# A change to a kernel

A Trainium2 kernel in Tile. Each change is traced through the code before it is run; then its result is given, and at the end why.

## The inputs

From the reference program:

~~~python
kernel_name = 'mk_conv_preact_d2_conv_nchw256_329d81'
~~~

The reference program's inputs, by name, type and shape:

~~~text
x: float32 [4, 256, 48, 48]
L0_conv_conv_w: float32 [256, 256, 3, 3]
L0_conv_conv_b: float32 [256]
L0_conv_bn_gamma: float32 [256]
L0_conv_bn_beta: float32 [256]
L0_conv_bn_mean: float32 [256]
L0_conv_bn_var: float32 [256]
L0_conv_qkv_w: float32 [768, 256]
L0_conv_qkv_b: float32 [768]
L0_conv_proj_w: float32 [256, 256]
L0_conv_proj_b: float32 [256]
L1_conv_W_cat: float32 [45, 256, 3, 3]
L1_conv_W_scale: float32 [256, 1536, 1, 1]
L1_conv_gamma: float32 [256]
L1_conv_beta: float32 [256]
~~~

## The kernel

This version passes the check below. Parts that the changes do not touch are left out, as marked.

~~~python
from contextlib import ExitStack
import concourse.bass as bass
import concourse.tile as tile
from concourse import mybir
from concourse.masks import make_identity
from concourse._compat import with_exitstack
F32 = mybir.dt.float32
AF = mybir.ActivationFunctionType
ALU = mybir.AluOpType
AX = mybir.AxisListType
PSUM = bass.MemoryType.PSUM
B, C, HH, WW = 4, 256, 48, 48
N = HH * WW
P = 128
NH = C // P
HEADS = 8
D = C // HEADS
QS = float(D) ** -0.5
R = 8
CH = R * WW
NCK = N // CH
NT = N // P
TPC = CH // P
GSIZE = C // 32
DILATIONS = (1, 6, 12, 24, 36)
NG = 9 * len(DILATIONS)
EPS = 1e-5
PADW = WW + 2
QC = 512
SAFE = 60.0
DIRECT = (5, 11)
CONV_B, BN_G, BN_B, BN_M, BN_V, Q_B, K_B, PROJ_B, G1, B1 = range(10)
NVEC = 10
@with_exitstack
def conv_preact_kernel(
# ... lines 36 to 42 left out
    proj_w: bass.AP,
    cat_w: bass.AP,
    scale_w: bass.AP,
    out: bass.AP,
):
    nc = tc.nc
    const = ctx.enter_context(tc.tile_pool(name="const", bufs=1))
    small = ctx.enter_context(tc.tile_pool(name="small", bufs=2))
    vec = const.tile([P, NVEC, NH], F32, tag="vec", name="vec")
    nc.gpsimd.dma_start(out=vec, in_=vecs)
    ident = const.tile([P, P], F32, tag="ident", name="ident")
    make_identity(nc, ident)
    gsum = const.tile([P, P // GSIZE], F32, tag="gsum", name="gsum")
    nc.vector.tensor_reduce(
        gsum, ident.rearrange("p (g k) -> p g k", k=GSIZE), AX.X, ALU.add
    )
    gmat = const.tile([P, P], F32, tag="gmat", name="gmat")
    nc.vector.tensor_scalar(
        gmat.rearrange("p (g k) -> p g k", k=GSIZE),
        gsum.unsqueeze(2).to_broadcast([P, P // GSIZE, GSIZE]),
        1.0 / GSIZE,
        None,
        ALU.mult,
    )
    def rstd_of(dst, var):
        nc.vector.tensor_scalar(dst, var, EPS, None, ALU.add)
        nc.scalar.activation(dst, dst, AF.Sqrt)
        nc.vector.reciprocal(dst, dst)
    def group_stats(t, psum_tile, pool, tag):
        st = pool.tile([P, NH, NCK, 6], F32, tag="gn_st", name=f"gn_st_{tag}")
        mv = pool.tile([P, NH, 2], F32, tag="gn_mv", name=f"gn_mv_{tag}")
        for h in range(NH):
            for c in range(NCK):
                nc.vector.bn_stats(st[:, h, c, :], t[:, h, c * CH : (c + 1) * CH])
            nc.vector.bn_aggr(mv[:, h, :], st[:, h].rearrange("p c s -> p (c s)"))
        return group_norm_of(mv, psum_tile, pool, tag)
    def group_norm_of(mv, psum_tile, pool, tag):
        mean = pool.tile([P, NH], F32, tag="gn_mean", name=f"gn_mean_{tag}")
        rstd = pool.tile([P, NH], F32, tag="gn_rstd", name=f"gn_rstd_{tag}")
        pm = psum_tile()
        nc.tensor.matmul(pm[:, :NH], gmat, mv[:, :, 0], start=True, stop=True)
        nc.vector.tensor_copy(mean, pm[:, :NH])
        d2 = pool.tile([P, NH], F32, tag="gn_d2", name=f"gn_d2_{tag}")
        nc.vector.tensor_tensor(d2, mv[:, :, 0], mean, ALU.subtract)
        nc.vector.tensor_tensor(d2, d2, d2, ALU.mult)
        nc.vector.tensor_tensor(d2, d2, mv[:, :, 1], ALU.add)
        pv = psum_tile()
        nc.tensor.matmul(pv[:, :NH], gmat, d2, start=True, stop=True)
        rstd_of(rstd, pv[:, :NH])
        return mean, rstd
    def normalized(pool, tag, name, t, mean, rstd):
        gn = pool.tile([P, NH, PADW * PADW], F32, tag=tag, name=name)
        gn = gn.rearrange("p h (r w) -> p h r w", w=PADW)
        nc.gpsimd.memset(gn[:, :, 0, :], 0.0)
        nc.gpsimd.memset(gn[:, :, PADW - 1, :], 0.0)
        nc.gpsimd.memset(gn[:, :, 1 : PADW - 1, 0], 0.0)
        nc.gpsimd.memset(gn[:, :, 1 : PADW - 1, PADW - 1], 0.0)
        for h in range(NH):
            nc.vector.tensor_scalar(
                gn[:, h, 1 : 1 + HH, 1 : 1 + WW],
                t[:, h, :].rearrange("p (r w) -> p r w", w=WW),
                mean[:, h : h + 1],
                rstd[:, h : h + 1],
                ALU.subtract,
                ALU.mult,
            )
        return gn
    def window(gn, h, r0, dy, dx):
        return gn[:, h, 1 + r0 + dy : 1 + r0 + dy + R, 1 + dx : 1 + dx + WW]
    def conv_norm(pool, tag):
        bn_s = pool.tile([P, NH], F32, tag="bn_s", name=f"bn_s_{tag}")
        bn_t = pool.tile([P, NH], F32, tag="bn_t", name=f"bn_t_{tag}")
        rstd_of(bn_s, vec[:, BN_V, :])
        nc.vector.tensor_tensor(bn_s, bn_s, vec[:, BN_G, :], ALU.mult)
        nc.vector.tensor_tensor(bn_t, vec[:, CONV_B, :], vec[:, BN_M, :], ALU.subtract)
        nc.vector.tensor_tensor(bn_t, bn_t, bn_s, ALU.mult)
        nc.vector.tensor_tensor(bn_t, bn_t, vec[:, BN_B, :], ALU.add)
        return bn_s, bn_t
    def batch_norm_of(yst, pool, tag):
        ymv = pool.tile([P, NH, 2], F32, tag="ymv", name=f"ymv_{tag}")
        ysc = pool.tile([P, NH], F32, tag="ysc", name=f"ysc_{tag}")
        ysh = pool.tile([P, NH], F32, tag="ysh", name=f"ysh_{tag}")
        for o in range(NH):
            nc.vector.bn_aggr(ymv[:, o, :], yst[:, o].rearrange("p c s -> p (c s)"))
        rstd_of(ysc, ymv[:, :, 1])
        nc.vector.tensor_tensor(ysc, ysc, vec[:, G1, :], ALU.mult)
        nc.vector.tensor_tensor(ysh, ymv[:, :, 0], ysc, ALU.mult)
        nc.vector.tensor_tensor(ysh, vec[:, B1, :], ysh, ALU.subtract)
        return ysc, ysh
    def general():
        x1_d = tc.dram_tile([B, P, NH, N], F32, name="g_x1")
        y_d = tc.dram_tile([B, P, NH, N], F32, name="g_y")
        st_d = tc.dram_tile([B, P, NH, NCK, 6], F32, name="g_st")
        with tc.tile_pool(name="g_x", bufs=1) as g_x, tc.tile_pool(
            name="g_s", bufs=2
        ) as g_s, tc.For_i(0, B, 1) as b:
            xt = g_x.tile([P, NH, N], F32, tag="gx", name="gx")
# ... lines 140 to 150 left out
            with tc.tile_pool(name="g_y", bufs=1) as g_y:
                yt = g_y.tile([P, NH, N], F32, tag="gy", name="gy")
                st = g_y.tile([P, NH, NCK, 6], F32, tag="gst", name="gst")
# ... lines 154 to 160 left out
        with tc.tile_pool(name="g_f", bufs=1) as g_f:
            st = g_f.tile([P, B, NH, NCK, 6], F32, tag="gst", name="gst_all")
            for b in range(B):
                nc.sync.dma_start(out=st[:, b], in_=st_d[b])
            sta = g_f.tile([P, NH, B * NCK, 6], F32, tag="gsta", name="gsta")
# ... lines 166 to 168 left out
            for b in range(B):
                yt = g_f.tile([P, NH, N], F32, tag="gy", name=f"gyf_{b}")
                xt = g_f.tile([P, NH, N], F32, tag="gx", name=f"gxf_{b}")
# ... lines 172 to 183 left out
    def general_layer0(xt, g_s):
        with tc.tile_pool(name="g_w0", bufs=1) as w0, tc.tile_pool(
            name="g_act0", bufs=1
        ) as act0, tc.tile_pool(name="g_work0", bufs=2) as work0, tc.tile_pool(
            name="g_ps_s", bufs=3, space=PSUM
        ) as ps_s, tc.tile_pool(name="g_ps_a", bufs=1, space=PSUM) as ps_a:
            wc = w0.tile([P, NH, 9, C], F32, tag="wc", name="g_wc")
            wqkv = w0.tile([P, NH, 3, C], F32, tag="wqkv", name="g_wqkv")
            wp = w0.tile([P, NH, C], F32, tag="wp", name="g_wp")
            vb = w0.tile([P, C], F32, tag="vb", name="g_vb")
# ... lines 194 to 197 left out
            ones = w0.tile([P, D], F32, tag="ones", name="g_ones")
            nc.vector.memset(ones, 1.0)
            neg = w0.tile([P, P], F32, tag="neg", name="g_neg")
            nc.vector.memset(neg, -1.0)
            bn_s, bn_t = conv_norm(w0, "g")
            def ps2(name):
                return ps_s.tile([P, 2, 512], F32, tag="s", name=name)
            mean, rstd = group_stats(xt, lambda: ps2("g_ps_st")[:, 0, :], g_s, "g0")
            gn = normalized(act0, "a", "g_gn", xt, mean, rstd)
            hid = act0.tile([P, NH, N], F32, tag="h", name="g_hid")
# ... lines 208 to 223 left out
            q = act0.tile([P, NH, PADW * PADW], F32, tag="a", name="g_q")
            k_ = act0.tile([P, NH, N], F32, tag="k", name="g_k")
            vT = act0.tile([P, NT, C], F32, tag="v", name="g_vT")
# ... lines 227 to 256 left out
            ao = act0.tile([P, NH, N], F32, tag="h", name="g_ao")
            for g in range(NH):
                for c in range(NCK):
                    cols = slice(c * CH, (c + 1) * CH)
                    mxp = work0.tile([P, TPC, 4, NCK], F32, tag="mxp", name=f"g_mxp_{g}_{c}")
                    mx = work0.tile([P, TPC, 4], F32, tag="mx", name=f"g_mx_{g}_{c}")
# ... lines 263 to 281 left out
                    mxb = work0.tile([P, TPC, P], F32, tag="mxb", name=f"g_mxb_{g}_{c}")
# ... lines 283 to 291 left out
                    mrow = work0.tile([P, CH], F32, tag="mrow", name=f"g_mrow_{g}_{c}")
                    nc.vector.tensor_copy(mrow, pt[:, 0, :CH])
                    num = ps_a.tile([P, 512], F32, tag="num", name=f"g_num_{g}_{c}")
                    den = ps_a.tile([P, 512], F32, tag="den", name=f"g_den_{g}_{c}")
                    for m in range(NT):
                        ps = []
                        for pair in range(2):
# ... lines 299 to 316 left out
                            p = work0.tile(
# ... lines 318 to 332 left out
                    rden = work0.tile([P, CH], F32, tag="rden", name=f"g_rden_{g}_{c}")
# ... lines 334 to 352 left out
    def general_layer1(xt, yt, st, g_s):
        with tc.tile_pool(name="g_w1", bufs=1) as w1, tc.tile_pool(
            name="g_work1", bufs=2
        ) as work1, tc.tile_pool(name="g_ps_1", bufs=1, space=PSUM) as ps_1:
            wcat = w1.tile([P, NH, 9, NG], F32, tag="wcat", name="g_wcat")
            wsc = w1.tile([P, (1 + len(DILATIONS)) * NH, C], F32, tag="wsc", name="g_wsc")
            nc.sync.dma_start(out=wcat, in_=cat_w)
            nc.sync.dma_start(out=wsc, in_=scale_w)
            def misc(name):
                return ps_1.tile([P, 512], F32, tag="misc", name=name, bufs=2)
# ... lines 363 to 365 left out
            for c in range(NCK):
# ... lines 367 to 377 left out
                lg = work1.tile([NG, CH], F32, tag="lw", name=f"g_lg_{c}")
# ... lines 379 to 385 left out
                mx = work1.tile([P, nb], F32, tag="mx1", name=f"g_mx1_{c}")
                nc.vector.tensor_reduce(mx, lt, AX.X, ALU.max)
                e = work1.tile([P, nb, 9], F32, tag="e1", name=f"g_e1_{c}")
# ... lines 389 to 392 left out
                sm = work1.tile([P, nb], F32, tag="sm1", name=f"g_sm1_{c}")
# ... lines 394 to 404 left out
                w = work1.tile([NG, CH], F32, tag="lw", name=f"g_w_{c}")
                nc.scalar.copy(w, pw[:NG, :CH])
                wv = w.rearrange("p (r w) -> p r w", w=WW)
                py = ps_1.tile([P, 2, 512], F32, tag="y", name=f"g_py_{c}")
                def mix(n, rhs):
                    for o in range(NH):
                        for i in range(NH):
                            nc.tensor.matmul(
                                py[:, o, :CH],
                                wsc[:, n * NH + i, o * P : (o + 1) * P],
                                rhs(i),
                                start=(n == 0 and i == 0),
                                stop=(n == len(DILATIONS) and i == NH - 1),
                            )
                mix(0, lambda i: window(gn, i, c * R, 0, 0))
                for n, d in enumerate(DILATIONS):
                    cat = work1.tile([P, NH, CH], F32, tag="cat", name=f"g_cat_{c}_{n}")
# ... lines 422 to 425 left out
                    for sy, sx in taps:
# ... lines 427 to 434 left out
                        pb = ps_1.tile([P, 512], F32, tag="w", name=f"g_wb_{c}_{k}", bufs=2)
# ... lines 436 to 452 left out
                        prod = work1.tile([P, NH, CH], F32, tag="prod", name=f"g_prod_{c}_{k}")
# ... lines 454 to 461 left out
    hsum = const.tile([P, P // D], F32, tag="hsum", name="hsum")
    nc.vector.tensor_reduce(hsum, ident.rearrange("p (g k) -> p g k", k=D), AX.X, ALU.add)
    hmat = const.tile([P, P], F32, tag="hmat", name="hmat")
# ... lines 465 to 468 left out
    bound = const.tile([P, B, NH], F32, tag="bound", name="bound")
    x1_d = tc.dram_tile([B, P, NH, N], F32, name="x1_d")
    with tc.tile_pool(name="w0", bufs=1) as w0, tc.tile_pool(
        name="act0", bufs=1
    ) as act0, tc.tile_pool(name="work0", bufs=2) as work0, tc.tile_pool(
        name="ps_s", bufs=3, space=PSUM
    ) as ps_s, tc.tile_pool(
        name="ps_a", bufs=1, space=PSUM
    ) as ps_a, tc.manual_schedule():
        def load_x(b):
            t = act0.tile([P, NH, N], F32, tag="x", name=f"x_{b}")
            for h in range(NH):
                nc.sync.dma_start(
                    out=t[:, h, :],
                    in_=x[b, h * P : (h + 1) * P].rearrange("c r w -> c (r w)"),
                )
            return t
        xt = load_x(0)
        wc = w0.tile([P, NH, 9, C], F32, tag="wc", name="wc")
        wqkv = w0.tile([P, NH, 3, C], F32, tag="wqkv", name="wqkv")
        wp = w0.tile([P, NH, C], F32, tag="wp", name="wp")
        vb = w0.tile([P, C], F32, tag="vb", name="vb")
# ... lines 491 to 495 left out
        ones = w0.tile([P, D], F32, tag="ones", name="ones")
        nc.gpsimd.memset(ones, 1.0)
        bn_s, bn_t = conv_norm(w0, "f")
        def ps2(name):
            return ps_s.tile([P, 2, 512], F32, tag="s", name=name)
        def ps_den(name):
            return ps_a.tile([P, 512], F32, tag="den", name=name)
        def qkv_of(b, gn):
            hid = act0.tile([P, NH, N], F32, tag="h", name=f"hid_{b}")
# ... lines 505 to 520 left out
            q = act0.tile([P, NH, PADW * PADW], F32, tag="a", name=f"q_{b}")
            k_ = act0.tile([P, NH, N], F32, tag="k", name=f"k_{b}")
            vT = act0.tile([P, NT, C], F32, tag="v", name=f"vT_{b}")
# ... lines 524 to 558 left out
        def bound_of(b, q, k_):
            qm = small.tile([P, NH], F32, tag="qm", name=f"qm_{b}")
            km = small.tile([P, NH], F32, tag="km", name=f"km_{b}")
# ... lines 562 to 571 left out
        def attention(b, q, k_, vT, spare):
            ao = act0.tile([P, NH, N], F32, tag="h", name=f"ao_{b}")
            units = [(g, q0) for q0 in range(0, N, QC) for g in range(NH)]
            heads = [slice(j * D, (j + 1) * D) for j in range(4)]
            def scores(u, m):
# ... lines 577 to 588 left out
                for pair in range(2):
                    p = work0.tile(
# ... lines 591 to 596 left out
            def weigh(u, m, ps):
                g, q0 = units[u]
                n = min(QC, N - q0)
                if m == 0:
                    state[u] = dict(
                        num=ps_a.tile([P, 512], F32, tag="num", name=f"num_{b}_{u}"),
                        acc=work0.tile([P, 4, QC], F32, tag="acc", name=f"acc_{b}_{u}"),
# ... lines 604 to 617 left out
                elif m == 0:
                    st["first"] = ps
                else:
                    for pair in range(2):
                        a = st["acc"][:, 2 * pair : 2 * pair + 2, :n]
                        other = st["first"][pair][:, :, :n] if m == 1 else a
                        nc.vector.tensor_tensor(a, other, ps[pair][:, :, :n], ALU.add)
                if m == NT - 1:
                    st["out"] = work0.tile([P, QC], F32, tag="out", name=f"no_{b}_{u}")
                    nc.vector.tensor_copy(st["out"][:, :n], st["num"][:, :n])
            def sums(u, rhs, start, stop):
                for j, r in enumerate(heads):
                    nc.tensor.matmul(state[u]["den"][r, : rhs[j].shape[1]], ones, rhs[j],
                                     start=start, stop=stop)
            def close(u):
                g, q0 = units[u]
                n = min(QC, N - q0)
                st = state.pop(u)
                state[u] = st
                sums(u, [st["acc"][:, j, :n] for j in range(4)], False, True)
                state.pop(u)
                t = work0.tile([P, QC], F32, tag="rden", name=f"rt_{b}_{u}")
                nc.vector.transpose(t[:, :n], st["den"][:, :n])
                rc = work0.tile([P, QC // D], F32, tag="rc", name=f"rc_{b}_{u}")
                nc.vector.reciprocal(
                    rc[:, : n // D], t[:, :n].rearrange("p (k d) -> p k d", d=D)[:, :, 0]
                )
                nc.vector.transpose(
                    t[:, :n].rearrange("p (k d) -> p k d", d=D),
                    rc[:, : n // D].unsqueeze(2).to_broadcast([P, n // D, D]),
                )
                nc.vector.tensor_tensor(
                    ao[:, g, q0 : q0 + n], st["out"][:, :n], t[:, :n], ALU.mult
                )
            steps = [(u, m) for u in range(len(units)) for m in range(NT)]
            prev = None
            for i, (u, m) in enumerate(steps):
                ps = scores(u, m)
                if prev is not None:
                    weigh(*steps[i - 1], prev)
                prev = ps
                if m == 2 and u:
                    close(u - 1)
                if m > 4 and u > 1 and spare:
                    spare.pop(0)()
            weigh(*steps[-1], prev)
            close(len(units) - 1)
            return ao
        def project(b, ao):
            for c in range(NCK):
                cols = slice(c * CH, (c + 1) * CH)
                xr = work0.tile([P, NH, CH], F32, tag="xr", name=f"xr_{b}_{c}")
                nc.sync.dma_start(
                    out=xr,
                    in_=x[b, :, c * R : (c + 1) * R].rearrange("(h p) r w -> p h (r w)", p=P),
                )
                pp = ps2(f"pp_{b}_{c}")
                for o in range(NH):
                    for g in range(NH):
                        nc.tensor.matmul(
                            pp[:, o, :CH],
                            wp[:, g, o * P : (o + 1) * P],
                            ao[:, g, cols],
                            start=(g == 0),
                            stop=(g == NH - 1),
                        )
                    nc.vector.scalar_tensor_tensor(
                        out=xr[:, o, :], in0=pp[:, o, :CH],
                        scalar=vec[:, PROJ_B, o : o + 1], in1=xr[:, o, :],
                        op0=ALU.add, op1=ALU.add,
                    )
                nc.sync.dma_start(out=x1_d[b, :, :, cols], in_=xr)
        class Stats:
            def __init__(self, b, t):
                self.b, self.t = b, t
                self.st = small.tile([P, NH, NCK, 6], F32, tag="st0", name=f"st0_{b}")
                self.mv = small.tile([P, NH, 2], F32, tag="mv0", name=f"mv0_{b}")
            def pieces(self):
                def part(h, c):
                    nc.vector.bn_stats(self.st[:, h, c, :], self.t[:, h, c * CH : (c + 1) * CH])
                def whole(h):
                    nc.vector.bn_aggr(self.mv[:, h, :], self.st[:, h].rearrange("p c s -> p (c s)"))
                return [lambda h=h, c=c: part(h, c) for h in range(NH) for c in range(NCK)] + [
                    lambda h=h: whole(h) for h in range(NH)
                ]
            def finish(self):
                return group_norm_of(self.mv, lambda: ps_den(f"ps_st_{self.b}"), small, f"f0_{self.b}")
        stats = Stats(0, xt)
        for piece in stats.pieces():
            piece()
        for b in range(B):
            mean, rstd = stats.finish()
            gn = normalized(act0, "a", f"gn_{b}", xt, mean, rstd)
            spare = []
            if b + 1 < B:
                xt = load_x(b + 1)
                stats = Stats(b + 1, xt)
                spare = stats.pieces()
            q, k_, vT = qkv_of(b, gn)
            bound_of(b, q, k_)
            ao = attention(b, q, k_, vT, spare)
            project(b, ao)
    with tc.tile_pool(name="w1", bufs=1) as w1, tc.tile_pool(
        name="act1", bufs=1
    ) as act1, tc.tile_pool(name="work1", bufs=2) as work1, tc.tile_pool(
        name="ps_w", bufs=3, space=PSUM
    ) as ps_w, tc.tile_pool(name="ps_1", bufs=1, space=PSUM) as ps_1:
        wcat = w1.tile([P, NH, 9, NG], F32, tag="wcat", name="wcat")
        wsc = w1.tile([P, (1 + len(DILATIONS)) * NH, C], F32, tag="wsc", name="wsc")
        nc.sync.dma_start(out=wcat, in_=cat_w)
        xs = []
        for b in range(B):
            t = act1.tile([P, NH, N], F32, tag=f"x{b}", name=f"x1_{b}")
            nc.sync.dma_start(out=t, in_=x1_d[b])
            xs.append(t)
        nc.gpsimd.dma_start(out=wsc, in_=scale_w)
        ys = [act1.tile([P, NH, N], F32, tag=f"y{b}", name=f"y{b}") for b in range(B)]
        yst = act1.tile([P, NH, B * NCK, 6], F32, tag="yst", name="yst")
        def misc(name):
            return ps_1.tile([P, 512], F32, tag="misc", name=name)
        for b in range(B):
            mean, rstd = group_stats(xs[b], lambda: misc(f"ps_st1_{b}"), small, f"f1_{b}")
            gn = normalized(act1, "gn", f"gn1_{b}", xs[b], mean, rstd)
            def guidance(c):
                pg = misc(f"pg_{b}_{c}")
                for i in range(NH):
                    for k in range(9):
                        nc.tensor.matmul(
                            pg[:NG, :CH],
                            wcat[:, i, k, :],
                            window(gn, i, c * R, k // 3 - 1, k % 3 - 1),
                            start=(i == 0 and k == 0),
                            stop=(i == NH - 1 and k == 8),
                        )
                lg = work1.tile([NG, CH], F32, tag="lw", name=f"lg_{b}_{c}")
                nc.scalar.copy(lg, pg[:NG, :CH])
                return lg
            def taps_softmax(c, lg):
                nb = TPC * len(DILATIONS)
                pt = misc(f"pt1_{b}_{c}")
                for t in range(TPC):
                    nc.tensor.transpose(
                        pt[:, t * NG : (t + 1) * NG],
                        lg[:, t * P : (t + 1) * P],
                        ident[:NG, :NG],
                    )
                lt = pt[:, : TPC * NG].rearrange("p (n k) -> p n k", k=9)
                mx = small.tile([P, nb], F32, tag="mx1", name=f"mx1_{b}_{c}")
                nc.vector.tensor_reduce(mx, lt, AX.X, ALU.max)
                e = small.tile([P, nb, 9], F32, tag="e1", name=f"e1_{b}_{c}")
                nc.vector.tensor_tensor(
                    e, lt, mx.unsqueeze(2).to_broadcast([P, nb, 9]), ALU.subtract
                )
                nc.scalar.activation(e, e, AF.Exp)
                sm = small.tile([P, nb], F32, tag="sm1", name=f"sm1_{b}_{c}")
                nc.vector.tensor_reduce(sm, e, AX.X, ALU.add)
                nc.vector.reciprocal(sm, sm)
                nc.vector.tensor_tensor(
                    e, e, sm.unsqueeze(2).to_broadcast([P, nb, 9]), ALU.mult
                )
                pw = misc(f"pw_{b}_{c}")
                ef = e.rearrange("p n k -> p (n k)")
                for t in range(TPC):
                    nc.tensor.transpose(
                        pw[:NG, t * P : (t + 1) * P],
                        ef[:, t * NG : (t + 1) * NG],
                        ident,
                    )
                w = work1.tile([NG, CH], F32, tag="lw", name=f"w_{b}_{c}")
                nc.scalar.copy(w, pw[:NG, :CH])
                return w
            def branch(c, n, w):
                d = DILATIONS[n]
                on_pool = n % 2 == 0
                eng = nc.gpsimd if on_pool else nc.vector
                cat = work1.tile([P, NH, CH], F32, tag="cat", name=f"cat_{b}_{c}_{n}")
                if on_pool:
                    acc = cat
                else:
                    acc = ps_1.tile([P, 2, 512], F32, tag="acc", name=f"acc_{b}_{c}_{n}")
                accv = acc[:, :, :CH].rearrange("p h (r w) -> p h r w", w=WW)
                wv = w.rearrange("p (r w) -> p r w", w=WW)
                taps = [(0, 0)] + [
                    (sy, sx) for sy in (-1, 0, 1) for sx in (-1, 0, 1) if sy or sx
                ]
                for sy, sx in taps:
                    oy, ox = sy * d, sx * d
                    y0, y1 = max(c * R, -oy), min(c * R + R, HH - oy)
                    x0, x1 = max(0, -ox), min(WW, WW - ox)
                    if y0 >= y1 or x0 >= x1:
                        continue
                    k = 9 * n + 3 * (sy + 1) + sx + 1
                    nr, ncol = y1 - y0, x1 - x0
                    l0, l1 = y0 - c * R, y1 - c * R
                    pw = ps_w.tile([P, 512], F32, tag="w", name=f"wb_{b}_{c}_{k}")
                    nc.tensor.matmul(
                        pw[:, : nr * ncol],
                        ident[:NG, k : k + 1].to_broadcast([NG, P]),
                        wv[:, l0:l1, x0:x1],
                        start=True,
                        stop=True,
                    )
                    wb = (
                        pw[:, : nr * ncol]
                        .rearrange("p (r w) -> p r w", w=ncol)
                        .unsqueeze(1)
                        .to_broadcast([P, NH, nr, ncol])
                    )
                    src = gn[:, :, 1 + y0 + oy : 1 + y1 + oy, 1 + x0 + ox : 1 + x1 + ox]
                    if k % 9 == 4:
                        nc.vector.tensor_tensor(accv, wb, src, ALU.mult)
                        continue
                    prod = work1.tile(
                        [P, NH, CH], F32, tag="prod", name=f"prod_{b}_{c}_{k}", bufs=3
                    )
                    pv = prod[:, :, : nr * ncol].rearrange("p h (r w) -> p h r w", w=ncol)
                    nc.vector.tensor_tensor(pv, wb, src, ALU.mult)
                    dst = accv[:, :, l0:l1, x0:x1]
                    eng.tensor_tensor(dst, dst, pv, ALU.add)
                if not on_pool:
                    nc.scalar.copy(cat, acc[:, :, :CH])
                return cat
            def mix(py, n, rhs):
                for o in range(NH):
                    for i in range(NH):
                        nc.tensor.matmul(
                            py[:, o, :CH],
                            wsc[:, n * NH + i, o * P : (o + 1) * P],
                            rhs(i),
                            start=(n == 0 and i == 0),
                            stop=(n == len(DILATIONS) and i == NH - 1),
                        )
            w = taps_softmax(0, guidance(0))
            for c in range(NCK):
                lg = guidance(c + 1) if c + 1 < NCK else None
                py = ps_1.tile([P, 2, 512], F32, tag="y", name=f"py_{b}_{c}")
                mix(py, 0, lambda i: window(gn, i, c * R, 0, 0))
                prev = None
                w_next = None
                for n in range(len(DILATIONS)):
                    cat = branch(c, n, w)
                    if prev is not None:
                        mix(py, n, lambda i: prev[:, i, :])
                    prev = cat
                    if n == 2 and lg is not None:
                        w_next = taps_softmax(c + 1, lg)
                mix(py, len(DILATIONS), lambda i: prev[:, i, :])
                cols = slice(c * CH, (c + 1) * CH)
                nc.scalar.copy(ys[b][:, :, cols], py[:, :, :CH])
                for o in range(NH):
                    nc.vector.bn_stats(yst[:, o, b * NCK + c, :], ys[b][:, o, cols])
                w = w_next
        ysc, ysh = batch_norm_of(yst, small, "f")
        for b in range(B):
            for o in range(NH):
                y = ys[b][:, o, :]
                nc.scalar.activation(
                    y, y, AF.Identity, bias=ysh[:, o : o + 1], scale=ysc[:, o : o + 1]
                )
                eng = nc.vector if o == 0 else nc.gpsimd
                eng.tensor_tensor(y, y, xs[b][:, o, :], ALU.add)
                nc.sync.dma_start(
                    out=out[b, o * P : (o + 1) * P].rearrange("c r w -> c (r w)"), in_=y
                )
    def unsafe():
        with tc.tile_pool(name="flag", bufs=1) as fp, tc.tile_pool(
            name="ps_f", bufs=1, space=PSUM
        ) as ps_f:
            okay = fp.tile([P, B * NH], F32, tag="okay", name="okay")
            nc.vector.tensor_scalar(
                okay, bound.rearrange("p b g -> p (b g)"), SAFE, None, ALU.is_le
            )
            ones = fp.tile([P, 1], F32, tag="ones", name="flag_ones")
            nc.vector.memset(ones, 1.0)
            pf = ps_f.tile([P, 512], F32, tag="f", name="pf")
            nc.tensor.matmul(pf[:1, : B * NH], ones, okay, start=True, stop=True)
            count = fp.tile([1, 1], F32, tag="count", name="count")
            nc.vector.tensor_reduce(count, pf[:1, : B * NH], AX.X, ALU.add)
            flag = fp.tile([1, 1], mybir.dt.int32, tag="flag", name="flag")
            nc.vector.tensor_scalar(flag, count, P * B * NH - 0.5, None, ALU.is_lt)
            return nc.values_load(flag[0:1, 0:1], min_val=0, max_val=1)
    with tc.If(unsafe() > 0):
        general()
# ... lines 901 to 916 left out
):
    import numpy as np
    import concourse.bacc as bacc
    from concourse.bass_utils import run_bass_kernel_spmd
    def halves(w):
        w = np.asarray(w)
        w = w.reshape(w.shape[0] // P, P, *w.shape[1:])
        return np.ascontiguousarray(np.swapaxes(w, 0, 1))
    def conv_weight(w):
        w = np.asarray(w)
        return halves(w.reshape(w.shape[0], w.shape[1], 9).transpose(1, 2, 0))
    qkv_w = np.asarray(L0_conv_qkv_w).reshape(HEADS, 3, D, C)
    qkv_b = np.asarray(L0_conv_qkv_b).reshape(HEADS, 3, D)
# ... lines 930 to 941 left out
    arrays = {
# ... lines 943 to 947 left out
        "proj_w": halves(np.asarray(L0_conv_proj_w).T),
        "cat_w": conv_weight(L1_conv_W_cat),
        "scale_w": halves(np.asarray(L1_conv_W_scale).reshape(C, 6 * C).T),
    }
    nc = bacc.Bacc("TRN2", target_bir_lowering=False, num_devices=1)
    args = [
        nc.dram_tensor(f"in_{n}", a.shape, mybir.dt.from_np(a.dtype), kind="ExternalInput").ap()
        for n, a in arrays.items()
    ]
    args.append(nc.dram_tensor("out", (B, C, HH, WW), F32, kind="ExternalOutput").ap())
    with tile.TileContext(nc) as tc:
        conv_preact_kernel(tc, *args)
    r = run_bass_kernel_spmd(nc, [{f"in_{n}": a for n, a in arrays.items()}], core_ids=[0])
    return r.results[0]["out"]
~~~

## The check

Each version is built for the chip and then run in the instruction-level simulator with its race detector on. The run must end, and the outputs must be finite and agree with the reference within bounds. A version can fail by a data race, a semaphore race, a deadlock, NaN or inf, wrong values, a read of memory that it has not written, or a refusal by the build. The simulator fills memory that was never written with NaN and refuses most reads of bytes that still belong to an earlier tile. Tile gives a tile its slot at its first write; tiles of one tag take their slots in the order in which the code first writes them, while other ready work may be reordered; a deadlock over slots is found when the kernel is built.

## Change 1, to the kernel above

~~~diff
--- before.py
+++ after.py
@@ -5,6 +5,7 @@
 from concourse.masks import make_identity
 from concourse._compat import with_exitstack
 F32 = mybir.dt.float32
+F32R = mybir.dt.float32r
 AF = mybir.ActivationFunctionType
 ALU = mybir.AluOpType
 AX = mybir.AxisListType
@@ -721,123 +722,113 @@
         name="act1", bufs=1
     ) as act1, tc.tile_pool(name="work1", bufs=2) as work1, tc.tile_pool(
         name="ps_w", bufs=3, space=PSUM
-    ) as ps_w, tc.tile_pool(name="ps_1", bufs=1, space=PSUM) as ps_1:
+    ) as ps_w, tc.tile_pool(name="ps_1", bufs=1, space=PSUM) as ps_1, tc.manual_schedule():
         wcat = w1.tile([P, NH, 9, NG], F32, tag="wcat", name="wcat")
         wsc = w1.tile([P, (1 + len(DILATIONS)) * NH, C], F32, tag="wsc", name="wsc")
-        nc.sync.dma_start(out=wcat, in_=cat_w)
         xs = []
-        for b in range(B):
-            t = act1.tile([P, NH, N], F32, tag=f"x{b}", name=f"x1_{b}")
+        def load_x1(b):
+            t = act1.tile([P, NH, N], F32, tag="x1", name=f"x1_{b}", bufs=B - 1)
             nc.sync.dma_start(out=t, in_=x1_d[b])
             xs.append(t)
-        nc.gpsimd.dma_start(out=wsc, in_=scale_w)
+        for b in range(B - 1):
+            load_x1(b)
+            if b == 0:
+                nc.sync.dma_start(out=wcat, in_=cat_w)
+                nc.sync.dma_start(out=wsc, in_=scale_w)
         ys = [act1.tile([P, NH, N], F32, tag=f"y{b}", name=f"y{b}") for b in range(B)]
         yst = act1.tile([P, NH, B * NCK, 6], F32, tag="yst", name="yst")
+        pick = w1.tile([2 * NG, NG], F32R, tag="pick", name="pick")
+        nc.vector.tensor_tensor(
+            pick, ident[: 2 * NG, :NG], ident[: 2 * NG, NG : 2 * NG], ALU.add
+        )
+        lgs = [w1.tile([P, CH], F32, tag=f"lg{j}", name=f"lg{j}") for j in range(2)]
+        for lg in lgs:
+            nc.gpsimd.memset(lg, 0.0)
         def misc(name):
             return ps_1.tile([P, 512], F32, tag="misc", name=name)
-        for b in range(B):
-            mean, rstd = group_stats(xs[b], lambda: misc(f"ps_st1_{b}"), small, f"f1_{b}")
-            gn = normalized(act1, "gn", f"gn1_{b}", xs[b], mean, rstd)
-            def guidance(c):
-                pg = misc(f"pg_{b}_{c}")
-                for i in range(NH):
-                    for k in range(9):
+        def weights(b, gn, c):
+            pg = misc(f"pg_{b}_{c}")
+            for i in range(NH):
+                for k in range(9):
+                    for s in range(2):
                         nc.tensor.matmul(
-                            pg[:NG, :CH],
+                            pg[64 * s : 64 * s + NG, :CH],
                             wcat[:, i, k, :],
-                            window(gn, i, c * R, k // 3 - 1, k % 3 - 1),
+                            window(gn, i, (c + s) * R, k // 3 - 1, k % 3 - 1),
                             start=(i == 0 and k == 0),
                             stop=(i == NH - 1 and k == 8),
                         )
-                lg = work1.tile([NG, CH], F32, tag="lw", name=f"lg_{b}_{c}")
-                nc.scalar.copy(lg, pg[:NG, :CH])
-                return lg
-            def taps_softmax(c, lg):
-                nb = TPC * len(DILATIONS)
-                pt = misc(f"pt1_{b}_{c}")
+                    yield 650
+            lg = lgs[(c // 2) % 2]
+            for s in range(2):
+                nc.scalar.copy(lg[64 * s : 64 * s + NG, :], pg[64 * s : 64 * s + NG, :CH])
+            yield 0
+            pt = misc(f"pt1_{b}_{c}")
+            for t in range(TPC):
+                nc.tensor.transpose(
+                    pt[:, t * P : (t + 1) * P], lg[:, t * P : (t + 1) * P], ident
+                )
+            lt = pt[:, : TPC * P].rearrange("p (t j) -> p t j", j=64)[:, :, :NG]
+            nb = 2 * TPC * len(DILATIONS)
+            e = work1.tile([P, 2 * TPC, NG], F32, tag="e1", name=f"e1_{b}_{c}")
+            ek = e.rearrange("p t (n k) -> p (t n) k", k=9)
+            nc.vector.tensor_copy(e, lt)
+            yield 400
+            mx = small.tile([P, nb], F32, tag="mx1", name=f"mx1_{b}_{c}")
+            nc.vector.tensor_reduce(mx, ek, AX.X, ALU.max)
+            yield 0
+            nc.vector.tensor_tensor(
+                ek, ek, mx.unsqueeze(2).to_broadcast([P, nb, 9]), ALU.subtract
+            )
+            yield 0
+            nc.scalar.activation(e, e, AF.Exp)
+            sm = small.tile([P, nb], F32, tag="sm1", name=f"sm1_{b}_{c}")
+            yield 0
+            nc.vector.tensor_reduce(sm, ek, AX.X, ALU.add)
+            nc.vector.reciprocal(sm, sm)
+            yield 0
+            nc.vector.tensor_tensor(
+                ek, ek, sm.unsqueeze(2).to_broadcast([P, nb, 9]), ALU.mult
+            )
+            parts = work1.tile([P, 2 * TPC, 2, NG], F32, tag="parts", name=f"parts_{b}_{c}")
+            head = work1.tile([P, 2 * TPC, NG], F32R, tag="head", name=f"head_{b}_{c}")
+            yield 0
+            nc.vector.tensor_copy(head, e)
+            nc.vector.tensor_copy(parts[:, :, 0, :], head.bitcast(F32))
+            yield 0
+            nc.vector.tensor_tensor(
+                parts[:, :, 1, :], e, parts[:, :, 0, :], ALU.subtract
+            )
+            yield 0
+            out = []
+            for s in range(2):
+                pw = misc(f"pw_{b}_{c + s}")
                 for t in range(TPC):
                     nc.tensor.transpose(
-                        pt[:, t * NG : (t + 1) * NG],
-                        lg[:, t * P : (t + 1) * P],
-                        ident[:NG, :NG],
-                    )
-                lt = pt[:, : TPC * NG].rearrange("p (n k) -> p n k", k=9)
-                mx = small.tile([P, nb], F32, tag="mx1", name=f"mx1_{b}_{c}")
-                nc.vector.tensor_reduce(mx, lt, AX.X, ALU.max)
-                e = small.tile([P, nb, 9], F32, tag="e1", name=f"e1_{b}_{c}")
-                nc.vector.tensor_tensor(
-                    e, lt, mx.unsqueeze(2).to_broadcast([P, nb, 9]), ALU.subtract
-                )
-                nc.scalar.activation(e, e, AF.Exp)
-                sm = small.tile([P, nb], F32, tag="sm1", name=f"sm1_{b}_{c}")
-                nc.vector.tensor_reduce(sm, e, AX.X, ALU.add)
-                nc.vector.reciprocal(sm, sm)
-                nc.vector.tensor_tensor(
-                    e, e, sm.unsqueeze(2).to_broadcast([P, nb, 9]), ALU.mult
-                )
-                pw = misc(f"pw_{b}_{c}")
-                ef = e.rearrange("p n k -> p (n k)")
-                for t in range(TPC):
-                    nc.tensor.transpose(
-                        pw[:NG, t * P : (t + 1) * P],
-                        ef[:, t * NG : (t + 1) * NG],
+                        pw[: 2 * NG, t * P : (t + 1) * P],
+                        parts[:, 2 * t + s].rearrange("p a j -> p (a j)"),
                         ident,
                     )
-                w = work1.tile([NG, CH], F32, tag="lw", name=f"w_{b}_{c}")
-                nc.scalar.copy(w, pw[:NG, :CH])
-                return w
-            def branch(c, n, w):
-                d = DILATIONS[n]
-                on_pool = n % 2 == 0
-                eng = nc.gpsimd if on_pool else nc.vector
-                cat = work1.tile([P, NH, CH], F32, tag="cat", name=f"cat_{b}_{c}_{n}")
-                if on_pool:
-                    acc = cat
-                else:
-                    acc = ps_1.tile([P, 2, 512], F32, tag="acc", name=f"acc_{b}_{c}_{n}")
-                accv = acc[:, :, :CH].rearrange("p h (r w) -> p h r w", w=WW)
-                wv = w.rearrange("p (r w) -> p r w", w=WW)
-                taps = [(0, 0)] + [
-                    (sy, sx) for sy in (-1, 0, 1) for sx in (-1, 0, 1) if sy or sx
-                ]
-                for sy, sx in taps:
-                    oy, ox = sy * d, sx * d
-                    y0, y1 = max(c * R, -oy), min(c * R + R, HH - oy)
-                    x0, x1 = max(0, -ox), min(WW, WW - ox)
-                    if y0 >= y1 or x0 >= x1:
-                        continue
-                    k = 9 * n + 3 * (sy + 1) + sx + 1
-                    nr, ncol = y1 - y0, x1 - x0
-                    l0, l1 = y0 - c * R, y1 - c * R
-                    pw = ps_w.tile([P, 512], F32, tag="w", name=f"wb_{b}_{c}_{k}")
-                    nc.tensor.matmul(
-                        pw[:, : nr * ncol],
-                        ident[:NG, k : k + 1].to_broadcast([NG, P]),
-                        wv[:, l0:l1, x0:x1],
-                        start=True,
-                        stop=True,
-                    )
-                    wb = (
-                        pw[:, : nr * ncol]
-                        .rearrange("p (r w) -> p r w", w=ncol)
-                        .unsqueeze(1)
-                        .to_broadcast([P, NH, nr, ncol])
-                    )
-                    src = gn[:, :, 1 + y0 + oy : 1 + y1 + oy, 1 + x0 + ox : 1 + x1 + ox]
-                    if k % 9 == 4:
-                        nc.vector.tensor_tensor(accv, wb, src, ALU.mult)
-                        continue
-                    prod = work1.tile(
-                        [P, NH, CH], F32, tag="prod", name=f"prod_{b}_{c}_{k}", bufs=3
-                    )
-                    pv = prod[:, :, : nr * ncol].rearrange("p h (r w) -> p h r w", w=ncol)
-                    nc.vector.tensor_tensor(pv, wb, src, ALU.mult)
-                    dst = accv[:, :, l0:l1, x0:x1]
-                    eng.tensor_tensor(dst, dst, pv, ALU.add)
-                if not on_pool:
-                    nc.scalar.copy(cat, acc[:, :, :CH])
-                return cat
-            def mix(py, n, rhs):
+                w = work1.tile([2 * NG, CH], F32R, tag="w", name=f"w_{b}_{c + s}", bufs=4)
+                nc.scalar.copy(w, pw[: 2 * NG, :CH])
+                out.append(w)
+                yield 300
+            ready[b, c] = out
+        ready = {}
+        def taps_of(c, n):
+            d = DILATIONS[n]
+            moves = [(0, 0)] + [
+                (sy, sx) for sy in (-1, 0, 1) for sx in (-1, 0, 1) if sy or sx
+            ]
+            for sy, sx in moves:
+                oy, ox = sy * d, sx * d
+                y0, y1 = max(c * R, -oy), min(c * R + R, HH - oy)
+                x0, x1 = max(0, -ox), min(WW, WW - ox)
+                if y0 < y1 and x0 < x1:
+                    yield 9 * n + 3 * (sy + 1) + sx + 1, oy, ox, y0, y1, x0, x1
+        def filters(b, gn, c, w, pump):
+            py = ps_1.tile([P, 2, 512], F32, tag="y", name=f"py_{b}_{c}")
+            def mix(n, rhs):
                 for o in range(NH):
                     for i in range(NH):
                         nc.tensor.matmul(
@@ -847,35 +838,97 @@
                             start=(n == 0 and i == 0),
                             stop=(n == len(DILATIONS) and i == NH - 1),
                         )
-            w = taps_softmax(0, guidance(0))
+            def mix_of(n, cat):
+                return lambda: mix(n, lambda i: cat[:, i, :])
+            late = [lambda: mix(0, lambda i: window(gn, i, c * R, 0, 0))]
+            for n in range(len(DILATIONS)):
+                on_pool = n != 1
+                cat = work1.tile([P, NH, CH], F32, tag="cat", name=f"cat_{b}_{c}_{n}", bufs=3)
+                if on_pool:
+                    acc = cat
+                else:
+                    acc = ps_1.tile([P, 2, 512], F32, tag="acc", name=f"acc_{b}_{c}_{n}")
+                accv = acc[:, :, :CH].rearrange("p h (r w) -> p h r w", w=WW)
+                for at, (k, oy, ox, y0, y1, x0, x1) in enumerate(taps_of(c, n)):
+                    nr, ncol = y1 - y0, x1 - x0
+                    l0, l1 = y0 - c * R, y1 - c * R
+                    pw = ps_w.tile([P, 512], F32, tag="w", name=f"wb_{b}_{c}_{k}")
+                    nc.tensor.matmul(
+                        pw[:, : nr * WW],
+                        pick[:, k : k + 1].to_broadcast([2 * NG, P]),
+                        w[:, l0 * WW : l1 * WW],
+                        start=True,
+                        stop=True,
+                    )
+                    wb = (
+                        pw[:, : nr * WW]
+                        .rearrange("p (r w) -> p r w", w=WW)[:, :, x0:x1]
+                        .unsqueeze(1)
+                        .to_broadcast([P, NH, nr, ncol])
+                    )
+                    src = gn[:, :, 1 + y0 + oy : 1 + y1 + oy, 1 + x0 + ox : 1 + x1 + ox]
+                    if k % 9 == 4:
+                        nc.vector.tensor_tensor(accv, wb, src, ALU.mult)
+                    else:
+                        prod = work1.tile(
+                            [P, NH, CH], F32, tag="prod", name=f"prod_{b}_{c}_{k}", bufs=5
+                        )
+                        pv = prod[:, :, : nr * ncol].rearrange("p h (r w) -> p h r w", w=ncol)
+                        nc.vector.tensor_tensor(pv, wb, src, ALU.mult)
+                        dst = accv[:, :, l0:l1, x0:x1]
+                        eng = nc.gpsimd if on_pool else nc.vector
+                        eng.tensor_tensor(dst, dst, pv, ALU.add)
+                    if at in (2, 5) and late:
+                        late.pop(0)()
+                    pump(nr * ncol * 2)
+                if not on_pool:
+                    nc.scalar.copy(cat, acc[:, :, :CH])
+                late.append(mix_of(n + 1, cat))
+            return late, py
+        def close(b, c, py):
+            cols = slice(c * CH, (c + 1) * CH)
+            nc.scalar.copy(ys[b][:, :, cols], py[:, :, :CH])
+            for o in range(NH):
+                nc.vector.bn_stats(yst[:, o, b * NCK + c, :], ys[b][:, o, cols])
+        for b in range(B):
+            mean, rstd = group_stats(xs[b], lambda: misc(f"ps_st1_{b}"), small, f"f1_{b}")
+            gn = normalized(act1, "gn", f"gn1_{b}", xs[b], mean, rstd)
+            if b == 0:
+                load_x1(B - 1)
+            for _ in weights(b, gn, 0):
+                pass
+            ahead = iter(())
             for c in range(NCK):
-                lg = guidance(c + 1) if c + 1 < NCK else None
-                py = ps_1.tile([P, 2, 512], F32, tag="y", name=f"py_{b}_{c}")
-                mix(py, 0, lambda i: window(gn, i, c * R, 0, 0))
-                prev = None
-                w_next = None
-                for n in range(len(DILATIONS)):
-                    cat = branch(c, n, w)
-                    if prev is not None:
-                        mix(py, n, lambda i: prev[:, i, :])
-                    prev = cat
-                    if n == 2 and lg is not None:
-                        w_next = taps_softmax(c + 1, lg)
-                mix(py, len(DILATIONS), lambda i: prev[:, i, :])
-                cols = slice(c * CH, (c + 1) * CH)
-                nc.scalar.copy(ys[b][:, :, cols], py[:, :, :CH])
-                for o in range(NH):
-                    nc.vector.bn_stats(yst[:, o, b * NCK + c, :], ys[b][:, o, cols])
-                w = w_next
+                if c % 2 == 0 and c + 2 < NCK:
+                    ahead = weights(b, gn, c + 2)
+                owed = 0
+                def pump(elements):
+                    nonlocal owed
+                    owed += elements * 0.55
+                    while owed > 0:
+                        ns = next(ahead, None)
+                        if ns is None:
+                            owed = 0
+                            break
+                        owed -= max(ns, 300)
+                late, py = filters(b, gn, c, ready[b, c - c % 2][c % 2], pump)
+                for f in late:
+                    f()
+                close(b, c, py)
+                if c % 2 == 1:
+                    for _ in ahead:
+                        pass
         ysc, ysh = batch_norm_of(yst, small, "f")
-        for b in range(B):
+        x_0 = act1.tile([P, NH, PADW * PADW], F32, tag="gn", name="x1_0_again")
+        nc.sync.dma_start(out=x_0[:, :, :N], in_=x1_d[0])
+        xs[0] = x_0[:, :, :N]
+        for b in (1, 2, 3, 0):
             for o in range(NH):
                 y = ys[b][:, o, :]
                 nc.scalar.activation(
                     y, y, AF.Identity, bias=ysh[:, o : o + 1], scale=ysc[:, o : o + 1]
                 )
-                eng = nc.vector if o == 0 else nc.gpsimd
-                eng.tensor_tensor(y, y, xs[b][:, o, :], ALU.add)
+                nc.vector.tensor_tensor(y, y, xs[b][:, o, :], ALU.add)
                 nc.sync.dma_start(
                     out=out[b, o * P : (o + 1) * P].rearrange("c r w -> c (r w)"), in_=y
                 )
~~~

### Trace

1. Hunks in order.
- Adds `F32R`.
- Layer 1 pools gain `tc.manual_schedule()`. Tags `x0..x3` become one tag `x1` with `bufs=B - 1` = 3. `wsc` moves to the sync queue. New: `pick` (F32R, [90,45]) and `lg0`, `lg1` ([128,384], memset to 0). `guidance` and `taps_softmax` become the generator `weights`, two chunks at once in `misc`, at partitions 0 and 64. New `work1` tags: `e1`, `parts`, `head`, `w` (bufs 4). `taps_of` is split out, and `filters` allocates `py`.
- `filters` defers `mix` through `late`. `cat` gets bufs 3, `prod` bufs 5, and `on_pool = n != 1`. The broadcast matmul uses `pick` and whole rows. `load_x1(3)` follows `normalized` of b=0. `x1_d[0]` is reloaded under tag `gn`. The final adds all go to VectorE, in order 1,2,3,0.

2. SBUF, in bytes per partition.
- act1: x1 3×18432 = 55296, y 4×18432 = 73728, gn 20000, yst 1152; sum 150176.
- w1: wcat 3240, wsc 12288, pick 180, lg 3072; sum 18780.
- work1: e1 2×1080, parts 2×2160, head 2×1080, w 4×1536, cat 3×3072, prod 5×3072; sum 39360.
- const: vec 80, ident 512, gsum 64, gmat 512, hsum 16, hmat 512, bound 32; sum 1728.
- small (×2): st0 288, gn_st 288, mx1 120, sm1 120, about ten tags of 8 to 16 bytes; about 1900.
- Total is about 211950 before padding. The Trainium skill, "SBUF — State Buffer", gives about 208 KiB usable, which is 212992. The margin is about 1000 bytes.
- Padding to 32 bytes adds about 24 for wcat, 12 for pick, 48 for e1/head/parts, and about 500 for the small tags and const. That gives about 212500, under the limit by roughly 500 bytes.
- The old version used about 168600 + 15500 + 18400 + 4600 = 207100, so growth is about 5 KiB. It fits on these figures, but narrowly, and the exact usable size is not printed.

3. PSUM. ps_w takes 3 banks, misc 1, y 2, acc 2: 8 banks, unchanged.

4. Does tag `x1` deadlock? x1_3 needs the slot of x1_0. The readers of x1_0 are `group_stats` and `normalized` for b=0, both issued before `load_x1(B - 1)`. The final add would be a late reader, but `xs[0] = x_0[:, :, :N]` replaces it. x1_1 to x1_3 hold the three slots until the end, and no fifth tile asks for one. `x_0` takes the `gn` slot after the last reader of gn1_3, all of which precede `batch_norm_of`. The DMA writes [:N] of each half, and the add reads exactly that.

5. `misc` has one slot, and the order is pg, pt, pw(s=0), pw(s=1).
- pg is copied to `lg` before pt is written.
- pt is read by `tensor_copy(e, lt)` before `yield 400`.
- Each pw is copied to `w` before its yield.
- `filters` never uses `misc`. `for _ in ahead` guarantees that the generator is exhausted at the end of c=1 and c=3, and at c=5 `ahead` is already empty. So `group_stats` of the next b finds the slot free.

6. Two accumulation groups share pg's bank. s=0 writes partitions 0–44 (quadrants 0 and 1); s=1 writes 64–108 (quadrants 2 and 3). The Trainium skill, "PSUM — Partial Sum Buffer", says a first matmul clears bits only on the quadrants it writes, and that different column tiles may share a bank. Both groups read operands from partition 0 with K=128, so they are one row tile. Neither group clears the other's bits.

7. Reads of `lg`. The copies write rows 0–44 and 64–108; the transposes read all 128 rows. The remaining rows come from `nc.gpsimd.memset(lg, 0.0)`. In pt, column t·128 + 64·s + j splits with j=64 into index 2t+s, which matches `parts[:, 2 * t + s]`. pt[:, :384] is fully written by three transposes. `ek` merges (t n) over a contiguous e, so nb = 30.

8. Tag `w`, 4 slots. w0 and w1 are written before c=0. w2 and w3 are written during c=0/1 and take the other two slots. w4 and w5 are written during c=2/3 and take the slots of w0 and w1, whose readers ended at c=1. For the next b, w0 and w1 take the slots of w2 and w3. `ready[b, 2]` is set when the generator is drained at c=1, before the lookup at c=2. `ready` is bound before the first `weights` runs.

9. Tag `cat`, 3 slots, under program order: is `mix(n+1, cat_n)` issued before the first write of cat_{n+3}? Pops happen at `at` 2 and 5.
- d=1, c=0: rows 0–7, sy=−1 gives y0=1, so 9 taps.
- d=6: 9 taps.
- d=12, c=0: sy=−1 gives y0=12 > 8, so 6 taps and `at` reaches 5.
- d=24: one vertical side is always valid, so 6 taps.
- d=36, c=2 (rows 16–23): sy=+1 gives y1=12 and sy=−1 gives y0=36, so 3 taps and `at` reaches 2. The same holds at c=3.
- Every branch therefore pops at least once. mix0 pops in n=0, mix1 (cat0) in n=1, and so on to mix4 in n=4. mix5 runs in `for f in late`. Each cat is read in the following branch, well inside three slots.
- cat1 is written by `nc.scalar.copy` before its mix is queued.
- mix0 comes first with `start=(n == 0 and i == 0)`, once per o, in separate banks. `py` is first written after `close` of the previous chunk.

10. Accumulators and `prod`. The centre tap is first (k%9==4) and covers all 8 rows and 48 columns, so `accv` is wholly written before the adds. For n=1 the centre op reads PSUM `wb` plus SBUF and writes PSUM; the add has one PSUM input, `dst`. For the GpSimd branches `acc = cat` is SBUF, and so is `pv`. Each `prod` is consumed directly after it is written.

11. The broadcast. `pick[p,k] = ident[p,k] + ident[p,45+k]` selects rows k and 45+k, so the matmul adds head and remainder. `pw[:90]` is fully written by three transposes of [128,90]. The window `[:, :, x0:x1]` over whole rows of width WW gives the same weights as before. Head plus remainder equals e, up to rounding of the small remainder.

12. float32r legality. `pick` is written by VectorE and `w` by ScalarE, both as F32R tiles, and both matmul operands share the type. The moving size nr·48 is even and contiguous, and the output has 128 partitions. `head` is read through a `bitcast(F32)` by VectorE only. Whether the builder accepts F32R outputs on these engines, a zero-stride F32R stationary operand, or K=90, the Trainium skill does not say. This stays open as a refusal risk.

13. Names. The local `out = []` lives inside `weights` and leaves the kernel's `out` alone. `nonlocal owed` binds to the kernel function's variable. Tag `e1` in `work1` is separate from the pool used in `general_layer1`, whose lines are partly left out and untouched.

14. Weighing. The trace found no slot cycle, unwritten read or index error. All semaphores are generated by Tile. Two risks remain, both build refusals: the SBUF total about 500 bytes under the limit, and the float32r operands. The riskiest new access is x1_3 overwriting x1_0's slot, closed by `xs[0] = x_0[:, :, :N]`. The forecast is a pass, with refusal as the likeliest alternative.

Verdict before the run: it passes the check (chance of passing: 62 in 100).

### Result

The version passed the check. It also gave the right result on a Trainium2 chip.

## Why change 1 passed

A near version failed with a data race:

~~~text
PsumBankConflict: PSUM bank conflict (core 0): PE WRITE(pt1_0_0_14388) and the earlier PE WRITE(pt1_0_0_14388) both use PSUM bank 3, partitions 0-31, and nothing orders them: the earlier instruction is PE instruction #7587 and engine PE is only synchronized with PE instructions through #7586. PSUM collision: two Tensor Engine matmuls from different row tiles (stationary operands at SBUF partitions 0 and 64, tiling mode 64x128) write the same PSUM bank quadrant (partitions 0-127 and 0-127) without ordering. The PE array runs different row tiles of one tiling mode concurrently; on trn2 this is NRT error 1004 (PSUM_COLLISION) at 4 or more fp32 columns per matmul and silently wrong sums at 1-2 c [cut]
~~~

From that version to this one:

~~~diff
--- before.py
+++ after.py
@@ -742,4 +742,7 @@
             pick, ident[: 2 * NG, :NG], ident[: 2 * NG, NG : 2 * NG], ALU.add
         )
+        lgs = [w1.tile([P, CH], F32, tag=f"lg{j}", name=f"lg{j}") for j in range(2)]
+        for lg in lgs:
+            nc.gpsimd.memset(lg, 0.0)
         def misc(name):
             return ps_1.tile([P, 512], F32, tag="misc", name=name)
@@ -757,5 +760,5 @@
                         )
                     yield 650
-            lg = work1.tile([P, CH], F32, tag="lg", name=f"lg_{b}_{c}")
+            lg = lgs[(c // 2) % 2]
             for s in range(2):
                 nc.scalar.copy(lg[64 * s : 64 * s + NG, :], pg[64 * s : 64 * s + NG, :CH])
@@ -763,11 +766,7 @@
             pt = misc(f"pt1_{b}_{c}")
             for t in range(TPC):
-                for s in range(2):
-                    r = slice(64 * s, 64 * s + NG)
-                    nc.tensor.transpose(
-                        pt[:, t * P + 64 * s : t * P + 64 * s + NG],
-                        lg[r, t * P : (t + 1) * P],
-                        ident[r, r],
-                    )
+                nc.tensor.transpose(
+                    pt[:, t * P : (t + 1) * P], lg[:, t * P : (t + 1) * P], ident
+                )
             lt = pt[:, : TPC * P].rearrange("p (t j) -> p t j", j=64)[:, :, :NG]
             nb = 2 * TPC * len(DILATIONS)
~~~

The place most at risk is the transpose of `lg` into `pt`, one PSUM bank. `lg` holds two chunks, at partitions 0–44 and 64–108. The passing line, `nc.tensor.transpose(pt[:, t * P : (t + 1) * P], lg[:, t * P : (t + 1) * P], ident)`, reads all 128 partitions from partition 0, so the three writes come from one row tile.

The near version transposed `lg[r, ...]` with `r = slice(64 * s, 64 * s + NG)`. Its message names two PE writes of `pt1_0_0_14388` in bank 3, with stationary operands at partitions 0 and 64; likely s=0 and s=1 of one t. The rule comes from the message and from the Trainium skill, "PSUM — Partial Sum Buffer", which agree: different row tiles of one tiling mode writing one bank and quadrant need ordering in software, and disjoint columns do not help. Each write had 45 columns, above the 4 at which error 1004 is raised (not run on a chip).

The full-height read also covers rows 45–63 and 109–127, which no copy writes. `nc.gpsimd.memset(lg, 0.0)` on the lasting tiles `lgs` fills them. The original kernel's transposes read `lg` and `ident[:NG, :NG]` from partition 0, also one row tile.

The trace in hindsight. The forecast was right. The trace missed the risk that the near version shows: step 7 checked the `pt` transposes for unwritten rows and layout, not for row tiles, a test that step 6 applied to `pg` alone. Step 14 ranked the `x1` slot reuse as riskiest instead. Steps 4 to 10 together carried the pass.

Step 2 has one false figure: "48 for e1/head/parts" is 64 (16 + 16 + 32); the padded total stays near 212500. That step counted only printed tags. The result settles both open doubts: the SBUF total fits, and the build accepts the float32r operands of step 12, which also ran correctly on the chip.

To carry over. When a change stacks data at partitions 0 and 64 and feeds it to TensorE, check the start partition of the operands of every matmul or transpose that writes one PSUM bank and quadrant: different row tiles of one tiling mode there collide unless ordered. If one full-height transpose is used, check who writes the gap rows.
